# A change to a kernel

A Trainium2 kernel in raw Bass. Each change is traced through the code before it is run; then its result is given, and at the end why.

## The inputs

From the reference program:

~~~python
kernel_name = 'mk_conv_seq_d4_conv_nchw128_r2_268997'
~~~

The reference program's inputs, by name, type and shape:

~~~text
x: float32 [8, 64, 32, 32]
L0_conv_qkv_w: float32 [192, 64]
L0_conv_proj_w: float32 [64, 64]
L0_conv_attn_gn_g: float32 [64]
L0_conv_attn_gn_b: float32 [64]
L0_conv_he_dw_w: float32 [192, 1, 3, 3]
L0_conv_he_gn1_g: float32 [192]
L0_conv_he_gn1_b: float32 [192]
L0_conv_he_pw_w: float32 [192, 192]
L0_conv_he_gn2_g: float32 [192]
L0_conv_he_gn2_b: float32 [192]
L0_conv_alpha: float32 [1]
L0_conv_ffn_w1: float32 [128, 64]
L0_conv_ffn_gn1_g: float32 [128]
L0_conv_ffn_gn1_b: float32 [128]
L0_conv_ffn_w2: float32 [64, 128]
L0_conv_ffn_gn2_g: float32 [64]
L0_conv_ffn_gn2_b: float32 [64]
L1_conv_conv1_w: float32 [64, 64, 3, 3]
L1_conv_add1_w: float32 [64, 64, 3, 3]
L1_conv_bn1_g: float32 [64]
L1_conv_bn1_b: float32 [64]
L1_conv_conv2_w: float32 [64, 64, 3, 3]
L1_conv_add2_w: float32 [64, 64, 3, 3]
L1_conv_bn2_g: float32 [64]
L1_conv_bn2_b: float32 [64]
L2_conv_w1: float32 [64, 64, 3, 3]
L2_conv_w2: float32 [64, 64, 3, 3]
L2_conv_gamma1: float32 [64]
L2_conv_beta1: float32 [64]
L2_conv_mean1: float32 [64]
L2_conv_var1: float32 [64]
L2_conv_gamma2: float32 [64]
L2_conv_beta2: float32 [64]
L2_conv_mean2: float32 [64]
L2_conv_var2: float32 [64]
L3_conv_rb_w1: float32 [64, 64, 3, 3]
L3_conv_rb_b1: float32 [64]
L3_conv_rb_bn1: float32 [4, 64]
L3_conv_rb_w2: float32 [64, 64, 3, 3]
L3_conv_rb_b2: float32 [64]
L3_conv_rb_bn2: float32 [4, 64]
L3_conv_off_w: float32 [54, 64, 3, 3]
L3_conv_off_b: float32 [54]
L3_conv_dc_w: float32 [64, 64, 3, 3]
L3_conv_dc_b: float32 [64]
L3_conv_bn1: float32 [4, 64]
L3_conv_cv2_w: float32 [64, 64, 1, 1]
L3_conv_bn2: float32 [4, 64]
~~~

## The kernel

This version passes the check below. Parts that the changes do not touch are left out, as marked.

~~~python
from contextlib import ExitStack
import numpy as np
import concourse.bass as bass
from concourse import mybir
F32 = mybir.dt.float32
BF16 = mybir.dt.bfloat16
I32 = mybir.dt.int32
ALU = mybir.AluOpType
ACT = mybir.ActivationFunctionType
AX = mybir.AxisListType
ds = bass.ds
B, CH, H, W = 8, 64, 32, 32
HALVES = 2
NB = B // HALVES
PX = H * W
HP, WP = H + 2, W + 2
TAPS = 9
BANK = 512
NBANK = NB * PX // BANK
HW2 = H // 2
NTOK = HW2 * HW2
HEADS, HD = 8, 8
# ... lines 23 to 29 left out
DG = 2
CG = CH // DG
TP = H + 2
NENT = TP * TP
TILES = PX // 128
STEPS = TILES * HALVES
GK = DG * TAPS
# ... lines 37 to 105 left out
SMALL = ["ident", "mean8", "mean4", "sum8", "mean_pair", "half_nat", "half_perm", "head", "sub", "slots", "adder_out",
# ... lines 107 to 110 left out
class Stats:
# ... lines 112 to 117 left out
        self.scale, self.bias = sb(name + "_scale", [128, m]), sb(name + "_bias", [128, m])
        self.eps = None
    def dve(self, v, m, gamma, beta, eps, n=0):
        mean, dev, var, scale, bias = (t[:, 0:m] for t in (self.mean, self.dev, self.var, self.scale, self.bias))
# ... lines 122 to 151 left out
def program(nc, A, C, out):
    tables = [nc.dram_tensor(f"neighbours{b}", [HALVES * DG * NENT, 4 * CG], F32).ap() for b in range(NB)]
    outer = ExitStack()
    with outer:
        def osb(n, s, d=F32):
            return outer.enter_context(nc.sbuf_tensor(n, s, d))
        K = {n: osb("c_" + n, [128, C[n].shape[1]]) for n in SMALL}
        X = osb("X", [128, NB * PX])
        XP = osb("XP", [128, NB, HP, WP])
        PS = outer.enter_context(nc.psum_tensor("PS", [128, NBANK, BANK], F32))
# ... lines 162 to 178 left out
        def bank(k):
            return PS[:, k, :]
# ... lines 181 to 186 left out
                def sem(n):
                    if recycle:
                        recycled.append(nc.alloc_semaphore(name=f"{fn.__name__}_{n}"))
                        return recycled[-1]
                    return st.enter_context(nc.semaphore(f"{fn.__name__}_{n}"))
# ... lines 192 to 230 left out
        def attention(st, sb, sem):
            loads, vecs, ll_done, w_ps, w_sb = (sem(n) for n in ("loads", "vecs", "ll_done", "w_ps", "w_sb"))
# ... lines 233 to 255 left out
            with nc.Block() as blk:
                @blk.sync
                def _(sp):
                    def load(dst, src, done=loads):
                        sp.dma_start(dst, src).then_inc(done, 16)
# ... lines 261 to 280 left out
                    sp.wait_ge(loads, nload[0])
                @blk.scalar
                def _(a):
                    def load(dst, src):
                        a.dma_start(dst, src).then_inc(raws, 16)
# ... lines 286 to 298 left out
                    a.activation(KT[:, :, :, :].rearrange("p b t c -> p (b t c)"),
                                 PS[:, 6:8, :].rearrange("p a f -> p (a f)"), ACT.Copy).then_inc(kt_sb, 1)
                    a.wait_ge(dev_in, 1)
                    a.activation(SLOPE[:, :], row_sq[:, :], ACT.Sqrt, scale=STEP ** 2).then_inc(dev_done, 1)
# ... lines 303 to 309 left out
                def _(t):
                    t.wait_ge(loads, nload[0])
                    t.wait_ge(raws, nraw[0])
                    t.wait_ge(w_sb, 1)
# ... lines 314 to 316 left out
                    mm.then_inc(w_ps, 1)
                    t.wait_ge(w_sb, 2)
# ... lines 319 to 339 left out
                    t.wait_ge(w_sb, 2)
# ... lines 341 to 366 left out
                def _(v):
# ... lines 368 to 375 left out
                    v.drain().then_inc(w_sb, 1)
                    v.wait_ge(loads, nload[0])
# ... lines 378 to 394 left out
                    v.wait_ge(w_ps, 1)
# ... lines 396 to 401 left out
                    v.drain().then_inc(w_sb, 1)
# ... lines 403 to 467 left out
        def top_k(st, sb, sem):
            queried, s_ps, counted, aimed, signed, e_sb, cut, chosen, turned, pt_sb, o_ps, o_sb = (
                sem(n) for n in ("queried", "s_ps", "counted", "aimed", "signed", "e_sb", "cut", "chosen", "turned",
                                 "pt_sb", "o_ps", "o_sb"))
            ranked, checked, redo_in, redo_ps, ahead, zeroed, cleared, diag, dw_ps, dw_sb = (
                sem(n) for n in ("ranked", "checked", "redo_in", "redo_ps", "ahead", "zeroed", "cleared", "diag",
# ... lines 474 to 489 left out
            after = sb("after", [128, GROUPS, 4, CAND])
# ... lines 491 to 515 left out
            with nc.Block() as blk:
# ... lines 517 to 520 left out
                            g.tensor_scalar(DIAG[:, s, tap, :], K["ident"][:, :], HE[:, s, tap:tap + 1], None, ALU.mult)
# ... lines 522 to 529 left out
                def _(sp):
                    n = [0]
                    def load(dst, src):
                        sp.dma_start(dst, src).then_inc(ahead, 16)
# ... lines 534 to 561 left out
                    for table in tables:
                        for part in table.rearrange("r f -> (r f)").rearrange("(n p f) -> n p f", n=4, p=128):
                            sp.dma_start(part, zero[:, :]).then_inc(cleared, 16)
                    sp.wait_ge(ahead, n[0])
                    sp.wait_ge(cleared, 16 * 4 * NB)
# ... lines 567 to 630 left out
                def _(a):
# ... lines 632 to 639 left out
                    def count_aim(g):
# ... lines 641 to 643 left out
                        for u in range(4):
                            a.activation(sign[:, g % 2, u, :], scored(g)[:, u, :], ACT.Sign,
                                         bias=nthr[:, g % 2, u:u + 1], accum_out=over[:, g % 2, u:u + 1])
                        a.drain().then_inc(signed, 1)
                    def exponentials(g):
                        if g >= 2:
                            a.wait_ge(chosen, g - 1)
                        a.activation(flat(E[:, g % 2]), PS[:, 2 * (g % 2):2 * (g % 2) + 2, :]
                                     .rearrange("p a f -> p (a f)"), ACT.Exp, scale=float(HD) ** -0.5).then_inc(e_sb, 1)
                    def weights(g):
                        a.wait_ge(turned, g + 1)
                        if g:
                            a.wait_ge(o_ps, g)
                        a.activation(flat(PT[:, :, :]), PS[:, 4:6, :].rearrange("p a f -> p (a f)"),
                                     ACT.Copy).then_inc(pt_sb, 1)
                    def sums(g):
                        b, hh = g // 8, g % 8
                        a.wait_ge(o_ps, g + 1)
                        a.activation(SUMSj[:, b, :, hh, :], PS[:, 6, 0:4 * D1].rearrange("p (a m) -> p a m", a=2),
                                     ACT.Copy).then_inc(o_sb, 1)
                    def take_depthwise(g):
                        for s, k, tap in piece_of(g):
                            if tap == TAPS - 1:
                                a.wait_ge(dw_ps, 2 * s + k + 1)
                                a.activation(DWf[:, s, BANK * k:BANK * k + BANK], PS[:, 7, :],
                                             ACT.Copy).then_inc(dw_sb, 1)
# ... lines 670 to 687 left out
                def _(v):
# ... lines 689 to 702 left out
                    def select(g):
                        v.wait_ge(signed, g + 1)
                        v.wait_ge(e_sb, g + 1)
# ... lines 706 to 754 left out
        def top_k_exact(st, sb, sem):
# ... lines 756 to 758 left out
            stage = sb("stage", [128, 2, 2, 128])
            S = sb("S", [128, 4, NTOK])
# ... lines 761 to 770 left out
            with nc.Block() as blk:
# ... lines 772 to 778 left out
                def _(a):
                    def queries(g):
                        for par in range(2):
                            b, hh = (g >> 3), (g & 7)
                            a.activation(stage[:, par, :, :], qk_all[:, 0, ds(b * NTOK, NTOK)]
                                         .rearrange("p (t n) -> p t n", t=2), ACT.Copy,
                                         scale=K["head"][:, ds(hh * 2 + par, 1)])
                        a.drain().then_inc(staged, 1)
                    def take_scores(g):
                        a.wait_ge(s_ps, g + 1)
                        a.activation(flat(S), PS[:, 0:2, :].rearrange("p a f -> p (a f)"), ACT.Copy,
                                     scale=float(HD) ** -0.5)
# ... lines 791 to 794 left out
                    def finish(g, left):
                        a.wait_ge(p_done, g + 1)
                        a.activation(flat(EW), flat(WK), ACT.Exp)
                        a.drain().then_inc(e_done, 1)
                        a.wait_ge(pt_ps, g + 1)
                        a.activation(flat(PT), PS[:, 2:4, :].rearrange("p a f -> p (a f)"), ACT.Copy).then_inc(pt_sb, 1)
                        if left >= 1:
                            exponentials(g + 1)
                        if left >= 2:
                            a.wait_ge(s_used, g + 2)
                            take_scores(g + 2)
                        if left >= 3:
                            queries(g + 3)
                        a.wait_ge(o_ps, g + 1)
                        a.activation(SUMSf[:, ds(g * 4 * D1, 4 * D1)], PS[:, 4, 0:4 * D1], ACT.Copy)
                        a.drain()
# ... lines 811 to 888 left out
                    v.tensor_scalar(minus[:, :], K["ident"][:, :], -1.0, None, ALU.mult)
# ... lines 890 to 897 left out
        def high_bands(st, sb, sem):
            at_ps, at_sb, pr_ps, o_done = (sem(n) for n in ("at_ps", "at_sb", "pr_ps", "o_done"))
            AO = sb("AO", [128, NB * NTOK])
            Y = sb("Y", [128, NB, NTOK])
# ... lines 902 to 918 left out
            with nc.Block() as blk:
# ... lines 920 to 985 left out
                def _(a):
                    a.wait_ge(at_ps, 1)
                    a.activation(AO[:, :], PS[:, 0:2, :].rearrange("p a f -> p (a f)"), ACT.Copy).then_inc(at_sb, 1)
                    gn.act(a, 12)
                    a.wait_ge(silu_in, 1)
                    for m in range(12):
                        a.activation(act[:, m // NB, m % NB, :], dwf[:, m // NB, m % NB, :], ACT.Silu,
                                     scale=gn.scale[:, m:m + 1], bias=gn.bias[:, m:m + 1])
# ... lines 994 to 1024 left out
        def feed_forward(st, sb, sem):
# ... lines 1026 to 1031 left out
            with nc.Block() as blk:
# ... lines 1033 to 1055 left out
                def _(a):
                    for u in range(16):
                        a.wait_ge(f_ps, u + 1)
                        a.activation(f1[:, u // 8, BANK * (u % 8):BANK * (u % 8) + BANK], PS[:, u % 7, :],
                                     ACT.Copy).then_inc(f_sb, 1)
# ... lines 1061 to 1068 left out
                    for k in range(NBANK):
                        a.wait_ge(r_ps, k + 1)
                        a.activation(f2[:, BANK * k:BANK * k + BANK], PS[:, k % 7, :], ACT.Copy).then_inc(r_sb, 1)
# ... lines 1072 to 1109 left out
        def block_weights(v, dst, ps9, masks, cols=CH):
            for h in range(HALVES):
                v.tensor_scalar(dst[:, :, 64 * h:64 * h + cols], ps9, K[masks][:, h:h + 1], None, ALU.mult)
        def adder_weights(st, sb, sem):
            loads, w_ps = sem("loads"), sem("w_ps")
            total = sb("total", [128, CH])
            sign, signed = sb("sign", [128, TAPS * CH]), sb("signed", [128, TAPS, CH])
            with nc.Block() as blk:
                @blk.sync
                def _(sp):
                    sp.dma_start(sign[:, :], C["adder_sign"]).then_inc(loads, 16)
                    sp.wait_ge(loads, 16)
                @blk.gpsimd
                def _(g):
                    g.wait_ge(w_ps, 4)
# ... lines 1125 to 1127 left out
                def _(t):
                    for q in range(4):
# ... lines 1130 to 1132 left out
                        mm.then_inc(w_ps, 1)
                @blk.vector
                def _(v):
                    for q in range(4):
                        ps9 = PS[:, 2 * q:2 * q + 2, :].rearrange("p a (t o) -> p (a t) o", o=CH)[:, 0:TAPS, :]
                        v.wait_ge(w_ps, q + 1)
                        i = q // 2
                        if q % 2 == 0:
                            block_weights(v, WC[i], ps9, "half_perm" if q else "half_nat")
                            continue
                        v.tensor_copy(AW[i][:, :, :], ps9)
                        v.tensor_scalar(AN[i][:, :, :], ps9, -1.0, None, ALU.mult)
                        v.drain()
                        v.wait_ge(loads, 16)
# ... lines 1147 to 1149 left out
                        v.tensor_reduce(total[:, :], signed[:, :, :].rearrange("p t o -> p o t"), AX.X, ALU.add)
                        v.drain()
                        for h in range(HALVES):
                            v.tensor_scalar(WSUM[i][:, :].rearrange("p (j h i) -> p j h i", j=NJ, h=2)[:, :, h],
                                            total[:, :].rearrange("p (j i) -> p j i", i=NI),
                                            K["half_nat"][:, h:h + 1], None, ALU.mult)
                    v.drain()
        phase(adder_weights)
        class Quantiser:
            def __init__(self, sem, spare):
# ... lines 1160 to 1162 left out
                self.tanh, self.one_set, self.m_sb, self.m_ps, self.q_sb, self.w_ps = (
                    sem("q_" + n) for n in ("tanh", "one_set", "m_sb", "m_ps", "q_sb", "w_ps"))
# ... lines 1165 to 1171 left out
            def dve(self, v):
# ... lines 1173 to 1180 left out
                v.tensor_reduce(self.top, self.row, AX.X, ALU.max)
# ... lines 1182 to 1198 left out
            def pe_before(self, t, k):
                if k == 2:
                    t.wait_ge(self.m_sb, 1)
                    for i in range(2):
                        mm = t.matmul(PS[0:1, NBANK - 1, 64 * i:64 * i + 64], self.big[:, i:i + 1],
                                      K["ident"][0:64, 0:64], start=True, stop=True)
# ... lines 1205 to 1212 left out
            def pe_turn(self, t):
                for i in range(2):
                    for tap in range(TAPS):
                        mm = t.matmul(PS[:, 4 + 2 * i + tap // 8, 64 * (tap % 8):64 * (tap % 8) + 64],
                                      RAW2[:, i, :, tap], K["ident"][0:64, 0:64], start=True, stop=True)
                mm.then_inc(self.w_ps, 1)
            def dve_weights(self, v):
                v.wait_ge(self.w_ps, 1)
                for i, w in enumerate((W1, W2)):
                    block_weights(v, w, PS[:, 4 + 2 * i:6 + 2 * i, :].rearrange("p a (t o) -> p (a t) o", o=CH)
                                  [:, 0:TAPS, :], "half_nat")
                v.drain()
        def adder_layer(layer, src):
            def run(st, sb, sem):
                CP = sb("CP", [128, NB, HP, WP])
# ... lines 1228 to 1240 left out
                CBANK = CHUNK * PX // BANK
# ... lines 1242 to 1246 left out
                def made(ch, ty, r, engine):
                    return ty * mine[engine][-1] + (ch * 3 * mine[engine][-1] + mine[engine][r])
# ... lines 1249 to 1255 left out
                def weight(ty, tx, j, i):
                    return ds(ty * 3 * CH + (tx * CH + NI * j + i), 1)
                with nc.Block() as blk:
# ... lines 1259 to 1280 left out
                    def _(t):
                        for slot in range(SLOTS):
                            t.sem_inc(z_free[slot], 1)
                        for k in range(NBANK):
                            if quantiser:
                                quantiser.pe_before(t, k)
                            for tap in range(TAPS):
                                mm = t.matmul(bank(k), WC[layer][:, tap, :], patch(src, k, tap), start=(tap == 0),
                                              stop=(tap == TAPS - 1))
# ... lines 1290 to 1294 left out
                        for ch in range(NB // CHUNK):
                            banks = range(CBANK * ch, CBANK * ch + CBANK)
                            t.wait_ge(c_sb, CBANK * ch + CBANK)
                            for k in banks:
                                t.matmul(bank(k), WSUM[layer][:, :], ones[:, :].broadcast_to([128, BANK]),
                                         start=True, stop=False, skip_group_check=True)
                            with t.Fori(0, 3, 1) as ty:
                                for r, row in enumerate(rows):
                                    t.wait_ge(z_dve, made(ch, ty, r, "dve"))
                                    t.wait_ge(z_act, made(ch, ty, r, "act"))
                                    for k in banks:
                                        for j, (i, _, _) in enumerate(row):
                                            c = BANK * (k % CBANK)
                                            mm = t.matmul(PS[32 * j:32 * j + 32, k, :],
                                                          K["adder_out"][:, 32 * i:32 * i + 32],
                                                          Z[:, r % SLOTS, j, c:c + BANK], start=False, stop=False,
# ... lines 1311 to 1313 left out
                            for k in banks:
                                mm = t.matmul(bank(k), K["adder_x"][:, :], px_bank(BOX, k), start=False, stop=True,
                                              skip_group_check=True)
                            mm.then_inc(s_ps, 1)
                        gn.pe(t, 1, K["mean_pair"][:, :])
                        if layer:
                            t.wait_ge(normed, 1)
                            for k in range(NBANK):
                                t.matmul(bank(k), K["to_nat"][:, :], SO[:, BANK * k:BANK * k + BANK],
                                         start=True, stop=True).then_inc(nat_ps, 1)
                    @blk.scalar
                    def _(a):
# ... lines 1326 to 1328 left out
                        for k in range(NBANK):
                            a.wait_ge(c_ps, k + 1)
                            a.activation(px_bank(CP[:, :, 1:H + 1, 1:W + 1], k), bank2(k), ACT.Copy)\
                             .then_inc(c_sb, 1)
                        a.wait_ge(c_sb, NBANK)
                        for ch in range(NB // CHUNK):
                            with a.Fori(0, 3, 1) as ty:
                                for r, row in enumerate(rows):
# ... lines 1337 to 1340 left out
                                    for j, i, tx in maps:
                                        op = a.activation(z(r, j), seen(ch, ty, tx), ACT.Relu,
                                                          bias=ANf[:, weight(ty, tx, j, i)])
                                    op.then_inc(z_act, 1)
                            a.wait_ge(s_ps, ch + 1)
                            for k in range(CBANK * ch, CBANK * ch + CBANK):
                                a.activation(SO[:, BANK * k:BANK * k + BANK], bank(k), ACT.Copy).then_inc(s_sb, 1)
                        gn.act(a, 1)
                        if not layer:
                            a.wait_ge(normed, 1)
                            for b in range(NB):
                                a.activation(P2[:, b, 1:H + 1, 1:W + 1],
                                             SO[:, PX * b:PX * b + PX].rearrange("p (y x) -> p y x", y=H), ACT.Relu,
                                             scale=gn.scale[:, 0:1], bias=gn.bias[:, 0:1])
                            a.drain()
                    @blk.vector
                    def _(v):
# ... lines 1358 to 1382 left out
                        for k in range(NBANK):
                            v.wait_ge(s_sb, k + 1)
                            v.bn_stats(st6[:, k, :], SO[:, BANK * k:BANK * k + BANK])
# ... lines 1386 to 1391 left out
                        v.tensor_scalar(SO, SO, gn.scale[:, 0:1], gn.bias[:, 0:1], ALU.mult, ALU.add)
                        v.drain().then_inc(normed, 1)
                        for k in range(NBANK):
                            v.wait_ge(nat_ps, k + 1)
                            v.tensor_tensor(X[:, BANK * k:BANK * k + BANK], bank(k), X[:, BANK * k:BANK * k + BANK],
                                            ALU.add)
                        v.drain()
                        v.tensor_scalar(X[:, :], X[:, :], 0.0, None, ALU.max)
# ... lines 1400 to 1413 left out
        WB = [l3(f"WB{i}", [128, TAPS, 128]) for i in range(3)]
        INV, SHIFT = l3("INV", [128, 4]), l3("SHIFT", [128, 4])
        DC = l3("DC", [128, 5, CH])
        CV2 = l3("CV2", [128, 1, 128])
        AP = l3("AP", [128, NB, HP, WP], BF16)
        T1 = P2
        NG = STEPS * GK
# ... lines 1421 to 1427 stand in the diff
            VAL = sb("VAL", [128, 2, GK, CG])
            VT = sb("VT", [128, 2, 5, 128])
            Y = sb("Y", [128, 2, BANK])
            U = sb("U", [128, 2, BANK])
            T = sb("T", [128, PX])
            H2, OFF = sb("H2", [128, PX]), sb("OFF", [128, PX])
            HT, OT = sb("HT", [128, TILES, 128]), sb("OT", [128, TILES, 128])
            pos, low, above = sb("pos", [128, 2, NG]), sb("low", [128, 2, NG]), sb("above", [128, 2, NG])
            whole = sb("whole", [128, 2, NG], I32)
            mask = sb("mask", [128, STEPS, GK])
            IDX = sb("IDX", [128, 2, STEPS, GK], I32)
            W4 = sb("W4", [128, 2, STEPS, GK, 4])
            raw = [G[i][0:64, :, :].rearrange("p k f -> p (k f)")[:, 0:128 * TAPS].rearrange("p (c t) -> p c t", t=TAPS)
                   for i in range(3)]
            rest = G[3][0:64, :, :].rearrange("p k f -> p (k f)")
            rawdc = rest[:, 0:CH * TAPS].rearrange("p (c t) -> p c t", t=TAPS)
            dcs = rest[:, CH * TAPS:2 * CH * TAPS].rearrange("p (k c) -> p k c", c=CG)
            rawcv = rest[:, 2 * CH * TAPS:2 * CH * TAPS + 128]
            root2, root3 = sb("root2", [128, 2]), sb("root3", [128, 4])
            loads, gridded, cleared, root, rooted, split, w_ps, w_sb, scaled = (
                sem(n) for n in ("loads", "gridded", "cleared", "root", "rooted", "split", "w_ps", "w_sb", "scaled"))
            NLOAD = 16 * (1 + HALVES * (len(ws) + 1))
            quant_ps, quant_sb, acts, layer2_ps, layer2 = (
                sem(n) for n in ("quant_ps", "quant_sb", "acts", "layer2_ps", "layer2"))
            block1_ps, block1, block2_ps, block2 = (sem(n) for n in ("block1_ps", "block1", "block2_ps", "block2"))
            off_ps, off_sb, off_t_ps, off_t, h_t_ps, h_t, masked, indexed = (
                sem(n) for n in ("off_ps", "off_sb", "off_t_ps", "off_t", "h_t_ps", "h_t", "masked", "indexed"))
            stored = [sem(f"stored{b}") for b in range(NB)]
            arrived = [sem(f"arrived{i}") for i in range(RING)]
# ... lines 1457 to 1462 stand in the diff
            PREimg = PRE.rearrange("p k (y x) -> p (k y) x", x=W)
            NSTORE = 4 * 4 * HALVES * DG
            per_bank = 4 * HALVES
            def image(b):
                return slice(PX * b, PX * b + PX)
            def inner(t, b):
# ... lines 1469 to 1471 left out
            def convolve(t, w, src, b):
                for k in range(2):
                    for tap in range(TAPS):
                        mm = t.matmul(PS[:, 6 + k, :], w[:, tap, :], patch(src, 2 * b + k, tap), start=(tap == 0),
                                      stop=(tap == TAPS - 1))
                return mm
            def turn(t, src):
                for tl in range(TILES):
                    mm = t.transpose(PS[:, 6 + tl // 4, 128 * (tl % 4):128 * (tl % 4) + 128],
                                     src[:, 128 * tl:128 * tl + 128], K["ident"][:, :])
                return mm
            def stage_pe(t, b, s):
# ... lines 1484 to 1490 left out
                elif s == 2:
                    if b == 0:
                        t.wait_ge(w_sb, 1)
                    t.wait_ge(layer2, b + 1)
                    convolve(t, WB[0], XP, b).then_inc(block1_ps, 1)
                elif s == 3:
                    t.wait_ge(block1, b + 1)
                    convolve(t, WB[1], T1, b).then_inc(block2_ps, 1)
                elif s == 4:
# ... lines 1500 to 1505 stand in the diff
                    t.wait_ge(off_sb, b + 1)
                    turn(t, OFF).then_inc(off_t_ps, 1)
            def stage_act(a, b, s):
                if s == 0:
                    a.wait_ge(quant_ps, b + 1)
                    a.activation(T[:, :], PREf, ACT.Identity, scale=INV2[:, 0:1], bias=SHIFT2[:, 0:1])\
                     .then_inc(quant_sb, 1)
                elif s == 2:
                    a.wait_ge(block1_ps, b + 1)
                    a.activation(inner(T1, b), PREimg, ACT.Relu, scale=INV[:, 0:1], bias=SHIFT[:, 0:1])\
                     .then_inc(block1, 1)
                elif s == 4:
# ... lines 1518 to 1520 left out
                    a.activation(HT[:, :, :].rearrange("p t c -> p (t c)"), PREf, ACT.Copy).then_inc(h_t, 1)
                elif s == 5:
                    a.wait_ge(off_ps, b + 1)
                    a.activation(OFF[:, :], PREf, ACT.Identity, bias=BIAS3[:, 4:5]).then_inc(off_sb, 1)
                elif s == 6:
                    a.wait_ge(off_t_ps, b + 1)
                    a.activation(OT[:, :, :].rearrange("p t c -> p (t c)"), PREf, ACT.Copy)
                    a.drain().then_inc(off_t, 1)
                    a.activation(mask[:, :, :], off3[:, :, 2 * GK:3 * GK], ACT.Sigmoid).then_inc(masked, 1)
            def stage_dve(v, b, s):
# ... lines 1531 to 1538 left out
                elif s == 1:
                    v.wait_ge(layer2_ps, b + 1)
                    v.scalar_tensor_tensor(out=T[:, :], in0=PREf, scalar=INV2[:, 1:2], in1=X[:, image(b)],
# ... lines 1542 to 1549 left out
                    v.tensor_scalar(X[:, image(b)], T[:, :], 1.0 / LEVELS, None, ALU.mult)
                    v.tensor_scalar(inner(XP, b), square(T[:, :]), 1.0 / LEVELS, None, ALU.mult)
                    v.drain().then_inc(layer2, 1)
                elif s == 3:
                    v.wait_ge(block2_ps, b + 1)
                    v.scalar_tensor_tensor(out=H2[:, :], in0=PREf, scalar=INV[:, 1:2], in1=X[:, image(b)],
                                           op0=ALU.mult, op1=ALU.add)
                    v.drain()
                    v.tensor_scalar(H2[:, :], H2[:, :], SHIFT[:, 1:2], 0.0, ALU.add, ALU.max)
# ... lines 1559 to 1561 left out
                elif s == 6:
                    v.wait_ge(off_t, b + 1)
                    v.wait_ge(gridded, 48)
                    p3 = pos[:, :, :].rearrange("p a (t k) -> p a t k", k=GK)
                    for axis in range(2):
                        v.tensor_tensor(p3[:, axis], off3[:, :, axis:2 * GK:2],
                                        GR[:, axis, :].rearrange("p (t k) -> p t k", k=GK), ALU.add)
# ... lines 1569 to 1587 left out
                    v.tensor_copy(IDX[:, b % 2].rearrange("p t k -> p (t k)"), low[:, 0, :])
                    v.drain().then_inc(indexed, 1)
                    v.wait_ge(masked, b + 1)
                    mk = mask[:, :, :].rearrange("p t k -> p (t k)")
                    w4 = W4[:, b % 2].rearrange("p t k c -> p (t k) c")
                    v.tensor_tensor(above[:, 0, :], above[:, 0, :], mk, ALU.mult)
                    v.tensor_tensor(pos[:, 0, :], pos[:, 0, :], mk, ALU.mult)
# ... lines 1595 to 1637 stand in the diff
                    g.memset(AP[:, :, :, :], 0.0)
                    g.memset(WB[2][:, :, :], 0.0)
                    g.drain().then_inc(cleared, 1)
                    for th in range(NB * STEPS):
                        b, step = th // STEPS, th % STEPS
                        if step == 0:
                            g.wait_ge(indexed, b + 1)
                            g.wait_ge(stored[b], 16 * NSTORE)
                        if th >= RING:
                            g.wait_ge(used, th - RING + 1)
                        for k in range(GK):
                            g.indirect_dma_start(G[th % RING][:, k, :], None, tables[b],
                                                 bass.IndirectOffsetOnAxis(ap=IDX[:, b % 2, step, k:k + 1], axis=0))\
                             .then_inc(arrived[th % RING], 16)
                @blk.sync
                def _(sp):
                    def load(dst, src):
                        sp.dma_start(dst, src).then_inc(loads, 16)
                    load(rawdc, A["L3_conv_dc_w"].rearrange("o c ky kx -> o c (ky kx)"))
                    for h in range(HALVES):
                        for i, n in enumerate(ws):
                            load(raw[i][0:A["L3_conv_" + n].shape[0], 64 * h:64 * h + 64, :],
                                 A["L3_conv_" + n].rearrange("o c ky kx -> o c (ky kx)"))
                        load(rawcv[:, 64 * h:64 * h + 64], A["L3_conv_cv2_w"].rearrange("o c ky kx -> o (c ky kx)"))
                    for i, g in enumerate(GRIDS):
                        sp.dma_start(GR[:, i, :], C[g]).then_inc(gridded, 16)
                    sp.wait_ge(loads, NLOAD)
                    def write(b):
                        for h in range(HALVES):
                            sp.dma_start(out[NB * h + b].rearrange("c y x -> c (y x)"),
                                         X[64 * h:64 * h + 64, image(b)]).then_inc(written, 16)
                    for b in range(NB):
                        table = tables[b].rearrange("(q ey ex) (k c) -> q ey ex k c", q=HALVES * DG, ey=TP, k=4)
                        sp.wait_ge(h_t, b + 1)
                        for yr in range(4):
                            for dy in range(2):
                                for dx in range(2):
                                    first = yr - dy + 1
                                    for q in range(HALVES * DG):
                                        sp.dma_start(
                                            table[q, first:first + 29:4, 1 - dx:1 - dx + W, 2 * dy + dx, :]
                                            .rearrange("e x c -> x e c"),
                                            HT[32 * yr:32 * yr + 32, :, CG * q:CG * q + CG])\
                                          .then_inc(stored[b], 16)
                        if b:
                            sp.wait_ge(final, 2 * b)
                            write(b - 1)
                    sp.wait_ge(final, 2 * NB)
                    write(NB - 1)
                    sp.wait_ge(written, 16 * HALVES * NB)
                    for b in range(NB):
                        sp.wait_ge(stored[b], 16 * NSTORE)
# ... lines 1690 to 1700 stand in the diff
                        v.tensor_reduce(VAL[:, th % 2, :, :], gt[:, :, :].rearrange("p k (q c) -> p k c q", q=4),
# ... lines 1702 to 1718 stand in the diff
                    v.wait_ge(rooted, 1)
                    v.reciprocal(INV2[:, :], root2[:, :])
                    v.reciprocal(INV[:, :], root3[:, :])
                    v.tensor_tensor(SHIFT[:, :], BIAS3[:, 0:4], BV3[:, 2, :], ALU.subtract)
                    v.drain()
                    v.tensor_tensor(INV2[:, :], INV2[:, :], BV2[:, 0, :], ALU.mult)
                    v.tensor_tensor(INV[:, :], INV[:, :], BV3[:, 0, :], ALU.mult)
                    v.drain()
                    v.tensor_tensor(SHIFT2[:, :], INV2[:, :], BV2[:, 2, :], ALU.mult)
                    v.tensor_tensor(SHIFT[:, :], SHIFT[:, :], INV[:, :], ALU.mult)
                    v.drain()
                    v.tensor_tensor(SHIFT2[:, :], BV2[:, 1, :], SHIFT2[:, :], ALU.subtract)
                    v.tensor_tensor(SHIFT[:, :], SHIFT[:, :], BV3[:, 1, :], ALU.add)
                    v.tensor_scalar(INV2[:, 0:1], INV2[:, 0:1], 1.0 / LEVELS, None, ALU.mult)
                    v.tensor_scalar(INV2[:, 1:2], INV2[:, 1:2], 1.0 / LEVELS ** 2, None, ALU.mult)
                    v.drain().then_inc(scaled, 1)
                    v.wait_ge(loads, NLOAD)
                    for d in range(DG):
                        v.tensor_copy(dcs[:, TAPS * d:TAPS * d + TAPS, :],
# ... lines 1738 to 1744 stand in the diff
                        tl, h, k = th // 2, th % 2, th // per_bank
                        t.wait_ge(val, th + 1)
                        if th >= 2:
                            t.wait_ge(t_sb, th - 1)
                        flat = VAL[:, th % 2, :, :].rearrange("p k c -> p (k c)")
                        for c in range(5):
                            n = min(128, GK * CG - 128 * c)
                            o = 128 * c if c < 4 else 128 * (th % 2)
                            mm = t.transpose(PS[0:n, th % 2 if c < 4 else 2, o:o + 128],
                                             flat[:, 128 * c:128 * c + n], K["ident"][:, :])
# ... lines 1755 to 1792 stand in the diff
    import numpy as _np
    import concourse.bacc as _bacc
    from concourse import mybir as _mybir
    from concourse.bass_utils import run_bass_kernel_spmd as _run
    nc = _bacc.Bacc("TRN2", target_bir_lowering=False, num_devices=1)
    arrays, args, consts = {}, {}, {}
    for name, value in inputs.items():
# ... lines 1800 to 1805 left out
    out = nc.dram_tensor("out", (B, CH, H, W), F32, kind="ExternalOutput").ap()
# ... lines 1807 to 1809 left out
~~~

## The check

Each version is built for the chip and then run in the instruction-level simulator with its race detector on. The run must end, and the outputs must be finite and agree with the reference within bounds. A version can fail by a data race, a semaphore race, a deadlock, NaN or inf, wrong values, a read of memory that it has not written, or a refusal by the build. The simulator fills memory that was never written with NaN and refuses most reads of bytes that still belong to an earlier tile.

## Change 1, to the kernel above

~~~diff
--- before.py
+++ after.py
@@ -1421,7 +1421,6 @@
         GR = l3("GR", [128, 3, NG])
         def sampler(st, sb, sem):
             STAGES = 7
-            AT_STEP = {0: 0, 1: 1, 3: 2, 4: 3, 6: 4, 7: 5, 8: 6}
             RING = 4
             ws = ("rb_w1", "rb_w2", "off_w")
             G = [sb(f"G{i}", [128, GK, 4 * CG]) for i in range(RING)]
@@ -1457,6 +1456,8 @@
             used, val, t_ps, t_sb, d_ps, d_sb, leaky, e_ps, e_sb, final, written = (
                 sem(n) for n in ("used", "val", "t_ps", "t_sb", "d_ps", "d_sb", "leaky", "e_ps", "e_sb", "final",
                                  "written"))
+            valued, weighed = (sem(n) for n in ("valued", "weighed"))
+            WP = PS[:, 5, 0:GK * 4]
             off3 = OT[:, :, :].rearrange("p t (h c) -> p (t h) c", h=HALVES)
             PRE = PS[:, 6:8, :]
             PREf = PRE.rearrange("p k f -> p (k f)")
@@ -1500,6 +1501,8 @@
                     t.wait_ge(block2, b + 1)
                     turn(t, H2).then_inc(h_t_ps, 1)
                 elif s == 5:
+                    if b == 0:
+                        t.wait_ge(w_sb, 2)
                     t.wait_ge(h_t, b + 1)
                     convolve(t, WB[2], XP, b).then_inc(off_ps, 1)
                 else:
@@ -1595,43 +1598,53 @@
                     v.drain()
                     for c, (wy, wx) in enumerate(((above, above), (above, pos), (pos, above), (pos, pos))):
                         v.tensor_tensor(w4[:, :, c], wy[:, 0, :], wx[:, 1, :], ALU.mult)
-                    v.drain()
-            def weights_pe(t):
-                t.wait_ge(loads, NLOAD)
-                t.wait_ge(split, 1)
-                for i in range(3):
+                    v.drain().then_inc(valued, 1)
+            def weights_pe(t, part):
+                if part == 0:
+                    t.wait_ge(loads, NLOAD)
+                for i in ((0, 1), (2,))[part]:
                     m = A["L3_conv_" + ws[i]].shape[0]
                     for tap in range(TAPS):
-                        t.matmul(PS[:, 2 * i + tap // 8, 64 * (tap % 8):64 * (tap % 8) + m],
-                                 raw[i][0:m, :, tap], K["ident"][0:m, 0:m], start=True, stop=True)
-                t.matmul(PS[:, 1, 64:128], rawcv, K["ident"][0:64, 0:64], start=True, stop=True)
-                for c in range(5):
-                    n = min(4, GK - 4 * c) * CG
-                    mm = t.matmul(PS[0:n, 1, 128 + 64 * c:192 + 64 * c],
-                                  dcs.rearrange("o g c -> o (g c)")[:, 128 * c:128 * c + n],
-                                  K["ident"][0:64, 0:64], start=True, stop=True)
+                        mm = t.transpose(PS[:, 2 * i + tap // 8, 64 * (tap % 8):64 * (tap % 8) + m],
+                                         raw[i][0:m, :, tap], K["ident"][0:m, 0:m])
+                if part == 1:
+                    t.wait_ge(split, 1)
+                    t.transpose(PS[:, 1, 64:128], rawcv, K["ident"][0:64, 0:64])
+                    for c in range(5):
+                        n = min(4, GK - 4 * c) * CG
+                        mm = t.transpose(PS[0:n, 1, 128 + 64 * c:192 + 64 * c],
+                                         dcs.rearrange("o g c -> o (g c)")[:, 128 * c:128 * c + n],
+                                         K["ident"][0:64, 0:64])
                 mm.then_inc(w_ps, 1)
-            def weights_dve(v):
-                v.wait_ge(w_ps, 1)
-                v.wait_ge(cleared, 1)
-                for i in range(3):
+            def halved(a, dst, ps9, cols):
+                for h in range(HALVES):
+                    a.activation(dst[:, :, 64 * h:64 * h + cols], ps9, ACT.Copy, scale=K["half_nat"][:, h:h + 1])
+            def weights_act(a, part):
+                a.wait_ge(w_ps, part + 1)
+                if part:
+                    a.wait_ge(cleared, 1)
+                for i in ((0, 1), (2,))[part]:
                     m = A["L3_conv_" + ws[i]].shape[0]
-                    block_weights(v, WB[i], PS[:, 2 * i:2 * i + 2, :].rearrange("p a (t o) -> p (a t) o", o=CH)
-                                  [:, 0:TAPS, 0:m], "half_nat", m)
-                block_weights(v, CV2, PS[:, 1:2, 64:128], "half_nat")
-                v.tensor_copy(DC[:, 0:4, :], PS[:, 1, 128:384].rearrange("p (a o) -> p a o", o=CH))
-                v.tensor_copy(DC[0:64, 4, :], PS[0:64, 1, 384:448])
-                v.drain().then_inc(w_sb, 1)
-            def steps(engine, stage, weights, sample):
+                    halved(a, WB[i], PS[:, 2 * i:2 * i + 2, :].rearrange("p a (t o) -> p (a t) o", o=CH)
+                           [:, 0:TAPS, 0:m], m)
+                if part:
+                    halved(a, CV2, PS[:, 1:2, 64:128], 64)
+                    a.activation(DC[:, 0:4, :], PS[:, 1, 128:384].rearrange("p (a o) -> p a o", o=CH), ACT.Copy)
+                    a.activation(DC[0:64, 4, :], PS[0:64, 1, 384:448], ACT.Copy)
+                a.drain().then_inc(w_sb, 1)
+            def steps(engine, stage, weights, sample, finish, lag):
                 for s in range(STAGES):
                     stage(engine, 0, s)
-                    if s == 0 and weights:
-                        weights(engine)
+                    if s < 2 and weights:
+                        weights(engine, s)
                 for th in range(NB * STEPS):
                     sample(th)
-                    b, step = th // STEPS, th % STEPS
-                    if b + 1 < NB and step in AT_STEP:
-                        stage(engine, b + 1, AT_STEP[step])
+                    if th % per_bank == 0 and th:
+                        finish(th // per_bank - 1)
+                    b, s = th // STEPS, th % STEPS - lag
+                    if b + 1 < NB and s in range(STAGES):
+                        stage(engine, b + 1, s)
+                finish(NB * STEPS // per_bank - 1)
             with nc.Block() as blk:
                 @blk.gpsimd
                 def _(g):
@@ -1690,11 +1703,11 @@
                 @blk.vector
                 def _(v):
                     def sample(th):
-                        gt, w4 = G[th % RING], W4[:, (th // STEPS) % 2, th % STEPS]
+                        gt = G[th % RING]
                         v.wait_ge(arrived[th % RING], 16 * GK * (th // RING + 1))
+                        v.wait_ge(weighed, th + 1)
                         g3 = gt[:, :, :].rearrange("p k (q c) -> p (k q) c", q=4)
-                        v.tensor_tensor(g3, g3, w4.rearrange("p k q -> p (k q)").unsqueeze(2)
-                                        .broadcast_to([128, GK * 4, CG]), ALU.mult)
+                        v.tensor_tensor(g3, g3, WP.unsqueeze(2).broadcast_to([128, GK * 4, CG]), ALU.mult)
                         v.drain()
                         if th >= 2:
                             v.wait_ge(t_ps, th - 1)
@@ -1702,17 +1715,16 @@
                                         AX.X, ALU.add)
                         v.drain().then_inc(val, 1)
                         v.sem_inc(used, 1)
-                        if th % per_bank == per_bank - 1:
-                            k = th // per_bank
-                            y, u, x = Y[:, k % 2, :], U[:, k % 2, :], X[:, BANK * k:BANK * k + BANK]
-                            v.wait_ge(d_sb, k + 1)
-                            v.scalar_tensor_tensor(out=y, in0=y, scalar=0.1, in1=y, op0=ALU.mult, op1=ALU.max)
-                            v.drain().then_inc(leaky, 1)
-                            v.wait_ge(e_sb, k + 1)
-                            v.scalar_tensor_tensor(out=u, in0=u, scalar=0.1, in1=u, op0=ALU.mult, op1=ALU.max)
-                            v.drain()
-                            v.tensor_tensor(x, x, u, ALU.add)
-                            v.drain().then_inc(final, 1)
+                    def finish(k):
+                        y, u, x = Y[:, k % 2, :], U[:, k % 2, :], X[:, BANK * k:BANK * k + BANK]
+                        v.wait_ge(d_sb, k + 1)
+                        v.scalar_tensor_tensor(out=y, in0=y, scalar=0.1, in1=y, op0=ALU.mult, op1=ALU.max)
+                        v.drain().then_inc(leaky, 1)
+                        v.wait_ge(e_sb, k + 1)
+                        v.scalar_tensor_tensor(out=u, in0=u, scalar=0.1, in1=u, op0=ALU.mult, op1=ALU.max)
+                        v.drain()
+                        v.tensor_tensor(x, x, u, ALU.add)
+                        v.drain().then_inc(final, 1)
                     v.tensor_scalar(INV2[:, :], BV2[:, 3, :], 1e-5, None, ALU.add)
                     v.tensor_scalar(INV[:, :], BV3[:, 3, :], 1e-5, None, ALU.add)
                     v.drain().then_inc(root, 1)
@@ -1738,7 +1750,7 @@
                                       rawdc[:, CG * d:CG * d + CG, :].rearrange("o c k -> o k c"))
                     v.drain().then_inc(split, 1)
                     v.wait_ge(cleared, 1)
-                    steps(v, stage_dve, weights_dve, sample)
+                    steps(v, stage_dve, None, sample, finish, 1)
                 @blk.tensor
                 def _(t):
                     def sample(th):
@@ -1755,38 +1767,50 @@
                         mm.then_inc(t_ps, 1)
                         t.wait_ge(t_sb, th + 1)
                         if th % per_bank == 0 and k >= 2:
-                            t.wait_ge(d_sb, k - 1)
+                            t.wait_ge(e_sb, k - 1)
                         for c in range(5):
                             n = min(128, GK * CG - 128 * c)
                             mm = t.matmul(PS[64 * h:64 * h + 64, 3 + k % 2, 128 * (tl % 4):128 * (tl % 4) + 128],
                                           DC[0:n, c, :], VT[0:n, th % 2, c, :], start=(c == 0), stop=(c == 4))
                         if th % per_bank == per_bank - 1:
                             mm.then_inc(d_ps, 1)
-                            t.wait_ge(leaky, k + 1)
-                            t.matmul(bank(5), CV2[:, 0, :], Y[:, k % 2, :], start=True, stop=True).then_inc(e_ps, 1)
-                    steps(t, stage_pe, weights_pe, sample)
+                    def finish(k):
+                        t.wait_ge(leaky, k + 1)
+                        t.matmul(bank(3 + k % 2), CV2[:, 0, :], Y[:, k % 2, :], start=True, stop=True)\
+                            .then_inc(e_ps, 1)
+                    steps(t, stage_pe, weights_pe, sample, finish, 0)
                 @blk.scalar
                 def _(a):
                     def sample(th):
                         k = th // per_bank
+                        if th == 0:
+                            weigh(0)
                         a.wait_ge(t_ps, th + 1)
                         a.activation(VT[:, th % 2, 0:4, :], PS[:, th % 2, :].rearrange("p (a c) -> p a c", c=128),
                                      ACT.Copy)
                         a.activation(VT[0:64, th % 2, 4, :], PS[0:64, 2, 128 * (th % 2):128 * (th % 2) + 128], ACT.Copy)
                         a.drain().then_inc(t_sb, 1)
+                        if th + 1 < NB * STEPS:
+                            weigh(th + 1)
                         if th % per_bank == per_bank - 1:
                             a.wait_ge(d_ps, k + 1)
                             a.activation(Y[:, k % 2, :], bank(3 + k % 2), ACT.Identity, scale=INV[:, 2:3],
                                          bias=SHIFT[:, 2:3]).then_inc(d_sb, 1)
-                            a.wait_ge(e_ps, k + 1)
-                            a.activation(U[:, k % 2, :], bank(5), ACT.Identity, scale=INV[:, 3:4],
-                                         bias=SHIFT[:, 3:4]).then_inc(e_sb, 1)
+                    def weigh(th):
+                        b, step = th // STEPS, th % STEPS
+                        if step == 0:
+                            a.wait_ge(valued, b + 1)
+                        a.activation(WP, W4[:, b % 2, step].rearrange("p k q -> p (k q)"), ACT.Copy).then_inc(weighed, 1)
+                    def finish(k):
+                        a.wait_ge(e_ps, k + 1)
+                        a.activation(U[:, k % 2, :], bank(3 + k % 2), ACT.Identity, scale=INV[:, 3:4],
+                                     bias=SHIFT[:, 3:4]).then_inc(e_sb, 1)
                     a.wait_ge(root, 1)
                     a.activation(root2[:, :], INV2[:, :], ACT.Sqrt)
                     a.activation(root3[:, :], INV[:, :], ACT.Sqrt)
                     a.drain().then_inc(rooted, 1)
                     a.wait_ge(scaled, 1)
-                    steps(a, stage_act, None, sample)
+                    steps(a, stage_act, weights_act, sample, finish, 1)
         phase(sampler)
         lay3.close()
 def kernel(**inputs):
~~~

### Trace

1. The diff in order.
 - `AT_STEP` goes.
 - Semaphores `valued` and `weighed` appear, and `WP = PS[:, 5, 0:72]` (GK = 18).
 - PE stage 5 waits `w_sb` 2 for b = 0.
 - Stage 6 on DVE increments `valued`.
 - Weight preparation is split in two parts. Matmuls become transposes into banks 0-3 (part 0) and 4, 5, 1 (part 1), and the copies move from DVE to ACT.
 - `steps` gets `finish` and `lag`.
 - DVE `sample` multiplies G by WP. DVE `finish(k)` is separated out.
 - PE moves the second matmul from bank 5 to bank 3+k%2 and waits `e_sb` k-1.
 - ACT gains `weigh` and `finish`, and takes the weights.

2. Transposes. `raw[i][0:m, :, tap]` is [m,128] and gives [128,m] with identity [m,m]; m is at most 64. `rawcv` [64,128] gives [128,64]. The `dcs` slices [64,n] give [n,64], with n = 128 four times and then 64, since 18*32 = 576. Output and input are both fp32, which the Trainium skill's PSUM page allows for transposes. Bank 1 columns end at 192+256 = 448, below 512. Every matmul replaced was already a product with the identity, so values stay. Legal.

3. ACT copies. `halved` writes `dst[:, :, 64*h:64*h+cols]` as [128,9,m] from PSUM [128,9,m], with a [128,1] scale. `queries` in the kernel uses the same Copy form with a pointer scale. WB[0] and WB[1] have all 128 columns written by the two halves. WB[2] has m = 54, so its remainder comes from the gpsimd memset, and part 1 waits `cleared` 1 before writing. DC's partitions 64:128 at chunk 4 are unwritten, but PE reads `DC[0:n, c, :]` with n = 64 there. Closed.

4. Who waits for the weights? PE stage 2 waits `w_sb` 1 (WB[0], WB[1]); stage 5 waits `w_sb` 2 (WB[2]). Samples come after stage 5 on PE, so CV2 and DC are covered. ACT drains before each increment. `raw` and `dcs` live in G. The gather into G[0] waits `indexed` 1, which follows PE's stage 6, and matmuls complete in program order, so the transposes have read G by then.

5. Could part 1 on PE overwrite what part 0 on ACT still reads? PE after `w_ps` 1 runs stage 1, transposes into banks 4 and 5, waits `split`, then writes bank 1 columns 64:448. No printed wait makes PE wait `w_sb` 1 before that; `split` comes from DVE before its steps. Stage 1's waits are in lines left out. ACT part 0 reads, for i = 0, the first nine 64-column groups of banks 0:2: all of bank 0 and bank 1 columns 0:64. For i = 1 it reads banks 2 and 3. Bytes are disjoint, so no data is overwritten. Bank 1 is shared, however, and the PSUM page says PE writing and ACT reading one bank and quadrant together collide even at disjoint columns.

6. Is that overlap likely in time? ACT starts i = 0 at `w_ps` 1: two activations of 576 elements, by the ScalarE page's formula about 0.75 µs each, so bank 1 is last read roughly 1.5 µs later. PE meanwhile has stage 1, of which the printed DVE lines show only that it fills both PRE banks and raises `layer2_ps`, then nine transposes of 54 rows. If stage 1 is a convolution, 18 matmuls of 512 columns need at least 18*213 ns = 3.8 µs even at the warm rate. ACT could only be late if its stage 0 lagged, and the printed stage 0 finishes with `quant_sb`, before part 0. The overlap is unordered on paper but improbable; this remains the open risk.

7. Deadlock in the start: PE runs s0, w0, s1, w1, s2. ACT runs s0, w0, (nothing), w1, s2. DVE increments `scaled` and `split` before `steps` and waits only `cleared`, raised by gpsimd before its gather loop. ACT w1 needs `w_ps` 2, needing `split`, which is available. No cycle.

8. WP, one buffer. th = 0: ACT `weigh(0)` waits `valued` 1, writes WP, `weighed` = 1; DVE waits 1 and reads. Part 1's bank 5 reads were earlier on ACT, drained, and PE's bank 5 writes ended before `w_ps` 2. th = 1: ACT writes WP after `t_ps` 1, which follows `val` 1, which follows DVE's drained multiply. Middle, th = 15: ACT calls `weigh(16)` and waits `valued` 2, incremented by DVE at its stage 6 at step 7 of image 0. Last, th = 63: th+1 = 64 is not weighed. The wait values are always th+1, with one incrementer.

9. DVE operand: G in SBUF times WP in PSUM, one PSUM tensor only, output SBUF; shape [128,72,32] with a broadcast. Legal. W4[b%2] is rewritten at step 7 of the previous image; ACT's last read of that half was met by DVE through `weighed`. Closed.

10. Lag. STEPS = 16. At th%16 = s PE issues stage s for b+1, after its sample. It needs the result of stage s-1, which ACT/DVE run at the same th (lag 1) after their samples; from PE, those samples need nothing later than its sample of that th. ACT/DVE stage s-1 needs PE's stage s-1 from the previous th. Example s = 5: PE waits `h_t` b+2, ACT stage 4 raises it at step 5. No cycle. The last ACT/DVE stage is at step 7.

11. `finish`. th = 8: all engines first run sample(8), then finish(0). DVE waits `d_sb` 1 (ACT sample 7), raises `leaky` 1; PE multiplies into bank 3; ACT reads bank 3, `e_sb` 1; DVE adds. PE sample(8) wrote bank 4, so there is no clash. th = 16, k = 2: PE sample waits `e_sb` 1, raised at th = 8. So bank 3 is free. th = 56, k = 7: waits `e_sb` 6, from finish(5) at th = 48. After the loop finish(7) runs with `d_sb` 8 from sample(63); `leaky` and `e_ps` reach 8, `final` 8 = 2*NB.

12. Does bank 3 lose ACT's reading of the first product? `leaky` k+1 follows DVE's wait on `d_sb` k+1, so the read precedes PE's second write. Y[k%2] is rewritten by ACT at sample 8(k+2)+7, after its own wait on `e_ps` k+1. U[k%2] is rewritten after `e_ps` k+3, hence after DVE's finish(k).

13. SP: iteration b waits `final` 2b, raised at th = 16b, then goes on to store b+1, needed only at th = 16(b+1). X of image b-1 is written by finish(2b-1) before that. HT's reuse wait is in lines left out (1518-1520), untouched by the change. No cycle shows.

14. Weighing: WP and the moved second product are ordered by `val`/`t_ps`/`weighed` and by `leaky`/`e_sb`. The one unordered place is bank 1, where PE part 1 follows ACT part 0 without a `w_sb` wait; its bytes are disjoint (0:64 against 64:448) and stage 1 plus nine transposes probably separate them. The riskiest new access is the single WP buffer, closed by `a.wait_ge(t_ps, th + 1)` ahead of `weigh(th + 1)`. The forecast is a pass, with a bank conflict as the second possibility.

Verdict before the run: it passes the check (chance of passing: 80 in 100).

### Result

The version failed with a data race.

~~~text
PsumBankConflict: PSUM bank conflict (core 0): PE WRITE(PS) and the earlier Activation READ(PS) both use PSUM bank 1, partitions 0-31, and nothing orders them: the earlier instruction is Activation instruction #1454 and engine PE is only synchronized with Activation instructions through #1452.
Prior Instruction I-21724 : ACT Activation out=[dt.float32@WB0_set+64:[[1152, 128], [128, 9], [1, 64]]] in=[dt.float32@PS_set:[[4096, 128], [1, 576]], 0, dt.float32@c_half_nat_set+1:[[2, 128], [1, 1]], 0] func=ActivationFunctionType.Copy 
Current Instruction I-20439 :  PE Matmult wait:S[sampler_split]>=1 out=[dt.float32@PS_set+576:[[4096, 128], [1, 64]]] in=[dt.float32@c_ident_set:[[128, 64], [1, 64]], dt.float32@sampler_G3_set+1152:[[2304, 64], [1, 128]]] start_tensor_calc=True stop_tensor_calc=True is_transpose=True tile_size=(64, 128) tile_position=(0, 0) 
~~~

## Trying a fix

Step 5 found this: PE I-20439 is the `rawcv` transpose, writing from element 576 (bank 1, column 64), and Activation #1454 is the second-half WB0 copy, reading elements 0:576. PE, synchronized only through #1452, must wait for `w_sb` 1 before bank 1.

~~~diff
--- before.py
+++ after.py
@@ -1610,4 +1610,5 @@
                 if part == 1:
                     t.wait_ge(split, 1)
+                    t.wait_ge(w_sb, 1)
                     t.transpose(PS[:, 1, 64:128], rawcv, K["ident"][0:64, 0:64])
                     for c in range(5):
~~~

ACT part 0 drains before raising `w_sb` to 1, so both WB0 copies precede every PE write to bank 1. ACT needs only `w_ps` 1, already raised, so no cycle forms. Its second increment follows the new wait through `w_ps` 2. Banks 4 and 5 are not read by part 0. The remaining risk is that the run stopped early, leaving the lagged schedule, WP and `finish` untested, with some waits in left-out lines. Chance of passing: 85 in 100.

The patched version passed the check.

The pass confirms that the missing order was the fault, and that no other check fails in the run; the patched version was not run on a chip. The added wait cures the fault. The words "every PE write to bank 1" above hold only for the writes from part 1 on: part 0's own transpose for tap 8 of `WB[0]` writes columns 0:64 of that bank before the copies, which read its result after `w_ps` 1. The wait gives up the overlap of PE's bank 1 transposes with ACT's part 0, the `WB[1]` copies from banks 2 and 3 included. The transposes into banks 4 and 5 still stand before it. The printed code shows no other place to mend.

## Why change 1 failed

The deciding rule is in the Trainium skill's PSUM page: accesses by PE and ACT to one bank and quadrant need an order, even at disjoint columns.

In the kernel before the change, every weight matmul preceded the single `w_ps` increment, and DVE read the banks only after it.

On a chip an overlap in time raises `PSUM_COLLISION` and can corrupt the read. Whether the two meet in time is not run.

The trace in hindsight. Step 5 found the exact pair and cited the right rule.

Step 6 then went wrong. It set estimated durations (1.5 µs against 3.8 µs) against a missing semaphore and called the overlap "improbable". The check tests ordering, so durations close nothing, and the 3.8 µs rested on stage 1 being a convolution, which was only supposed. Printed code already pointed to the fault: part 1 waits only `split`, a DVE increment, and `t.wait_ge(w_sb, 1)` stands in stage 2, later in `steps`, where it would be needless if the stage 1 lines left out held it.

Step 14 repeated the error with "stage 1 plus nine transposes probably separate them". It also offered disjoint bytes as partial comfort, against the bank rule step 5 had quoted, and called the WP buffer the riskiest new access although step 8 had shown it ordered.

Step 7 misstated that DVE waits only `cleared` before `steps`; it also waits `rooted` and `loads`. No cycle follows from that, and the patched version ran to its end. The trace named no second fault, and the run of the patched version showed none.

To carry over. When a PSUM hand-off between any two of PE, ACT and DVE is split into parts, list the banks each part reads and writes, counting a read that spills into the next bank. For every shared bank and quadrant, find the waits that order the two engines' accesses, directly or through another engine. Estimated durations and disjoint columns do not replace that order.
